# A change to a kernel

A Trainium2 kernel in raw Bass. Each change is traced through the code before it is run; then its result is given, and at the end why.

## The inputs

From the reference program:

~~~python
kernel_name = 'mk_prb_d1_jaxref_r8_3da866'
~~~

The reference program's inputs, by name, type and shape:

~~~text
L0_attn_x: float32 [16, 256, 128]
L0_attn_in_proj_w: float32 [4, 384, 128]
L0_attn_in_proj_b: float32 [4, 384]
L0_attn_out_proj_w: float32 [4, 128, 128]
L0_attn_out_proj_b: float32 [4, 128]
L0_attn_ffn1_w: float32 [4, 512, 128]
L0_attn_ffn1_b: float32 [4, 512]
L0_attn_ffn2_w: float32 [4, 128, 512]
L0_attn_ffn2_b: float32 [4, 128]
L0_attn_ln1_w: float32 [4, 128]
L0_attn_ln1_b: float32 [4, 128]
L0_attn_ln2_w: float32 [4, 128]
L0_attn_ln2_b: float32 [4, 128]
L0_attn_final_w: float32 [128]
L0_attn_final_b: float32 [128]
L0_ffn_router_prob: float32 [4, 256, 4]
L0_ffn_norm_w: float32 [128]
L0_ffn_norm_b: float32 [128]
L0_ffn_q_w: float32 [128, 128]
L0_ffn_q_b: float32 [128]
L0_ffn_k_w: float32 [128, 128]
L0_ffn_k_b: float32 [128]
L0_ffn_v_w: float32 [128, 128]
L0_ffn_v_b: float32 [128]
L0_ffn_o_w: float32 [128, 128]
L0_ffn_o_b: float32 [128]
~~~

## The kernel

This version passes the check below. Parts that the changes do not touch are left out, as marked.

~~~python
from contextlib import ExitStack
import numpy as np
import concourse.bass as bass
from concourse import mybir
F32 = mybir.dt.float32
F32R = mybir.dt.float32r
BF16 = mybir.dt.bfloat16
ALU = mybir.AluOpType
ACT = mybir.ActivationFunctionType
AX = mybir.AxisListType
P = 128
BATCH, T, D = 16, 256, 128
NT = T // P
LAYERS, FF = 4, 512
NF = FF // P
EPS = 1e-5
GROUPS = 4
# ... lines 18 to 20 left out
MAX_ROW = 127
MASKED = -1e30
A_Q, A_K, A_V, A_BV, A_BQ, A_BK, A_LNW, A_LNB, A_COLS = 0, 128, 256, 384, 512, 513, 514, 515, 516
C_O, C_BO, C_W1, C_W2, C_B2, C_LNW, C_LNB, C_B1, C_COLS = 0, 128, 256, 768, 1280, 1408, 1409, 1410, 1414
CF_COLS = 256
class Plan:
    def __init__(self, name, heads, causal, feed_forward, rounds):
        self.name, self.heads, self.causal, self.feed_forward, self.rounds = name, heads, causal, feed_forward, rounds
        self.dh = D // heads
        self.hg = heads // GROUPS
        self.scale = float(np.float32((self.dh if causal else D) ** -0.5))
        self.max_chunks = NT * self.hg // 2
# ... lines 33 to 89 stand in the diff
    eng.wait_ge(sem, value)
# ... lines 91 to 105 stand in the diff
            return ctx.enter_context(nc.sbuf_tensor(name, shape, dt))
        def ps(name, shape):
            return ctx.enter_context(nc.psum_tensor(name, shape, F32))
        def sem(name):
            return ctx.enter_context(nc.semaphore(name))
        state = sb("state", [P, BATCH, NT, D])
        rest = sb("rest", [P, BATCH, NT, D])
        wa = {"F": sb("wa_f", [P, A_COLS]), "L": sb("wa_l", [P, A_COLS])}
        wc = {"F": sb("wc_f", [P, CF_COLS]), "L": sb("wc_l", [P, C_COLS])}
# ... lines 115 to 117 left out
        qbd = {"L": sb("qbd_l", [P, 2, ENCODER.heads, T], F32R), "F": sb("qbd_f", [P, 2, EXPERT.heads, T], F32R)}
        kst = {"L": sb("kst_l", [P, 2, GROUPS, T], F32R), "F": sb("kst_f", [P, 2, GROUPS, T], F32R)}
        probs = sb("probs", [P, GROUPS, 3, 512])
        vst = {"L": sb("vst_l", [P, 2, NT, 2, 8, 32]), "F": sb("vst_f", [P, 2, NT, 1, 8, 32])}
# ... lines 122 to 133 left out
        hi = sb("hi", [P, 2, 2 * T], F32R)
        lo = sb("lo", [P, 2, 2 * T], F32R)
        negm = sb("negm", [P, 2, NT, 16])
        negt = sb("negt", [16, 2, NT, P], F32R)
        ost = sb("ost", [P, 2, 2, T])
# ... lines 139 to 147 left out
        identb = sb("identb", [P, P], BF16)
        maskf = sb("maskf", [P, 2, P])
        maskb = sb("maskb", [P, 2, P], BF16)
        masktf = sb("masktf", [P, 4, P])
        masktb = sb("masktb", [P, 4, P], BF16)
# ... lines 153 to 160 stand in the diff
        s_initv = sem("s_initv")
        s_rows = sem("s_rows")
        s_stats = sem("s_stats")
        s_mv = sem("s_mv")
        s_eps = sem("s_eps")
        s_rstd = sem("s_rstd")
        s_norm = sem("s_norm")
# ... lines 168 to 174 stand in the diff
        block = ctx.enter_context(nc.Block())
        @block.sync
        def _(sp):
# ... lines 178 to 183 left out
            for dst, src in ((wa["F"], wa_f), (wc["F"], wc_f), (fin, fin_w), (seg_rows, seg_in), (seg_cols, seg_out)):
                sp.dma_start(dst[:], src).then_inc(s_w, 16)
            sp.wait_ge(s_initv, 3)
            sp.dma_start(rq, rows_q[:, 2048:4096]).then_inc(s_rows, 16)
            def keep_parts(q, dmas, u, r, s):
                sc = split[s]
# ... lines 190 to 201 stand in the diff
                qd = qbd[plan.name][:, s].bitcast(F32).rearrange("p (g i) t -> p g i t", g=GROUPS)
                kd = kst[plan.name][:, s].bitcast(F32)
                for rep in range(3):
                    ks = sc[PARTS[1][rep]].rearrange("(g r) c t -> c r g t", g=GROUPS)[1]
                    sp.dma_start(kd[CH * rep:CH * rep + CH, :, :], ks).then_inc(q.stk[s], 16)
                    qs = sc[PARTS[0][rep]].rearrange("(g i d) c t -> c i d g t", g=GROUPS, i=plan.hg)[0]
# ... lines 208 to 267 stand in the diff
                    sp.wait_ge(s_final, 2 * m + s + 1)
                    sp.dma_start(ov[2 * m + s], fo[:, s, :, :]).then_inc(s_store[s], 16)
            for s in range(2):
                sp.wait_ge(s_store[s], 16 * BATCH // 2)
        @block.gpsimd
        def _(pool):
# ... lines 274 to 287 left out
            pool.tensor_copy(masktb[:], masktf[:]).then_inc(s_init, 1)
# ... lines 289 to 293 left out
            def inverse_deviation(q, stage, u, s):
# ... lines 295 to 297 left out
                settle(pool, passed_pool)
# ... lines 299 to 322 stand in the diff
                                last = pool.tensor_tensor(xb[:, s, t, :], state[:, bt, t, :], wc["L"][:, C_BO:C_BO + D], ALU.add)
                            last.then_inc(q.c_xb, 1)
                        else:
                            pool.wait_ge(s_norm, u + 1)
                            wait_past(pool, q.c_done, u - 1)
                            settle(pool, passed_pool)
                            pool.tensor_tensor(xb[:, s, :, :], state[:, u, :, :], rest[:, u, :, :], ALU.add)\
                                .then_inc(q.c_xb, 1)
                    elif step == "op" and plan.feed_forward:
                        inverse_deviation(q, "C", u, s)
                        wait_past(pool, q.c_done, BATCH + u - 1)
                        settle(pool, passed_pool)
                        for t in range(NT):
                            last = pool.tensor_tensor(xb2[:, s, t, :], state[:, u % BATCH, t, :], wc["L"][:, C_B2:C_B2 + D], ALU.add)
# ... lines 337 to 345 stand in the diff
            init = [0]
# ... lines 347 to 379 left out
                initial(dve.tensor_copy(kst["L"][ALIBI_ROW:P, s, :, :].rearrange("p g t -> p (g t)"), rk))
                initial(dve.tensor_copy(kst["F"][ALIBI_ROW:P, s, :, :].rearrange("p g t -> p (g t)"), rkf))
# ... lines 382 to 389 left out
            dve.wait_ge(s_w, 16 * 5)
# ... lines 391 to 396 stand in the diff
                dve.wait_ge(done, u + 1)
                settle(dve, passed_dve)
# ... lines 399 to 410 left out
            def split_queries_and_keys(plan, q, u, r, s):
                w = wa[plan.name]
                dve.wait_ge(q.a_qk, u + 1)
                wait_past(dve, q.a_lo, u - 1)
                dve.tensor_scalar(y[:, s, 0:T], dense[0][:, 0:T], w[:, A_BQ:A_BQ + 1], plan.scale, ALU.add, ALU.mult)\
                   .then_inc(q.a_y, 1)
# ... lines 417 to 424 stand in the diff
                wait_past(dve, q.b_pv, GROUPS * (u - 1))
                bias = wa[plan.name][:, A_BV:A_BV + D]
                halves = 2 if plan.causal else 1
                for h in range(halves):
                    width = D // halves
                    for t in range(NT):
                        i0 = dense[1][:, t * D + h * width:t * D + (h + 1) * width].rearrange("p (h d) -> p h d", d=plan.dh)
                        i1 = bias[:, h * width:(h + 1) * width].rearrange("p (h d) -> p h d", d=plan.dh)
# ... lines 433 to 452 stand in the diff
                dve.wait_ge(q.c_ot, u + 1)
                dve.reciprocal(rec[:, s, 0:slots], v[:, :, plan.dh]).then_inc(q.c_rec, 1)
                dve.wait_ge(q.c_rec, u + 1)
                wait_past(dve, q.c_at, u - 1)
# ... lines 457 to 469 stand in the diff
                            dve.wait_ge(q.c_done, u + 1)
# ... lines 471 to 478 stand in the diff
                        split_queries_and_keys(plan, q, u, r, s)
# ... lines 480 to 494 stand in the diff
                        if plan.feed_forward:
# ... lines 496 to 508 stand in the diff
                            dve.tensor_tensor(rest[:, bt, :, :], tmp[:, s, :, :], xb[:, s, :, :], ALU.add).then_inc(q.c_done, 1)
                    elif step == "xt2":
                        normalise(q, "C", u, s, state[:, bt])
                    elif step == "f2":
                        dve.wait_ge(q.c_f2, u + 1)
# ... lines 514 to 525 stand in the diff
            weight = fin[:, 0, :].unsqueeze(1).to_broadcast([P, NT, D])
            bias = fin[:, 1, :].unsqueeze(1).to_broadcast([P, NT, D])
            def finish(m, s):
# ... lines 529 to 534 left out
                dve.wait_ge(s_norm, BATCH + 3 * b + 1)
                dve.tensor_tensor(tmp[:, s, :, :], tmp[:, s, :, :], weight, ALU.mult).then_inc(s_norm, 1)
                dve.tensor_tensor(rest[:, b, :, :], rest[:, b, :, :], bias, ALU.add).then_inc(s_norm, 1)
                dve.wait_ge(s_norm, BATCH + 3 * b + 3)
# ... lines 539 to 544 left out
                    finish(m, s)
# ... lines 546 to 599 stand in the diff
                            if f % 2 == 0:
# ... lines 601 to 612 stand in the diff
                for k, src in enumerate(sources):
# ... lines 614 to 698 stand in the diff
                            for i in range(plan.hg):
                                if plan.causal:
                                    col, lead = i, half_ == 0 and kt == 0
                                    q0 = P * kt
                                    src = (probs[:, g[0], i // 2, (i % 2) * T:(i % 2 + 1) * T] if kt == 0 else
# ... lines 704 to 706 left out
                                else:
                                    col, lead, q0 = 2 * half_ + i, kt == 0, 0
# ... lines 709 to 743 stand in the diff
                                                 start=True, stop=True)
# ... lines 745 to 751 stand in the diff
                                                 wc["L"][:, C_W2 + f * D:C_W2 + (f + 1) * D], start=(f == 0),
# ... lines 753 to 770 stand in the diff
            pe.wait_ge(s_w, 16 * 5)
            run(EXPERT)
            pe.wait_ge(S["F"].c_done, BATCH)
# ... lines 774 to 797 left out
def kernel(**inputs):
# ... lines 799 to 806 left out
    wa, wc = [], []
# ... lines 808 to 829 left out
    for name, a in named.items():
        a = np.ascontiguousarray(a)
        arrays[f"in_{name}"] = a
        args.append(nc.dram_tensor(f"in_{name}", a.shape, mybir.dt.from_np(a.dtype), kind="ExternalInput").ap())
# ... lines 834 to 837 left out
~~~

## The check

Each version is built for the chip and then run in the instruction-level simulator with its race detector on. The run must end, and the outputs must be finite and agree with the reference within bounds. A version can fail by a data race, a semaphore race, a deadlock, NaN or inf, wrong values, a read of memory that it has not written, or a refusal by the build. The simulator fills memory that was never written with NaN and refuses most reads of bytes that still belong to an earlier tile.

## Change 1, to the kernel above

~~~diff
--- before.py
+++ after.py
@@ -33,57 +33,83 @@
         self.exp_chunks = 3 if causal else 2
         self.slot = 16 if causal else 32
         self.stack_dmas = 3 * self.hg + 3
-        self.a_jobs = {"xt": 1, "qk": 0, "v": 1}
-        self.c_jobs = {"ot": 0, "at": 1, "op": 0}
-        if feed_forward:
-            self.c_jobs.update({"xt2": 1, "f1a": 0, "f1b": 1, "f2": 0})
-    def steps(self, a=True, b=True, c=True):
-        late = [("ot", "C", 0), ("ot", "C", 1), ("at", "C", 0), ("at", "C", 1), ("op", "C", 0), ("op", "C", 1)]
+        self.units = 2 * rounds
+    def slot_steps(self, s):
+        out = [("negt", s)]
         if self.feed_forward:
-            late += [("xt2", "C", 0), ("f1", "C", 0), ("xt2", "C", 1), ("f1", "C", 1), ("f2", "C", 0), ("f2", "C", 1)]
-        if not c:
-            late = []
-        out = []
-        if b:
-            maxes = [("max", "B", s, g) for s in range(2) for g in range(GROUPS)]
-            per = -(-len(late) // 7) if late else 0
-            for k, m in enumerate(maxes):
-                out.append(m)
-                if k == 4:
-                    out.append(("negt", "B", 0))
-                out += late[:per]
-                late = late[per:]
-        out += late
-        ahead = [("ln", "A", 0), ("ln", "A", 1), ("xt", "A", 0), ("qk", "A", 0), ("xt", "A", 1), ("qk", "A", 1)]
-        behind = [[("v", "A", s), ("stack", "A", s)] for s in range(2)]
-        if not a:
-            ahead, behind = [], [[], []]
-        if not b:
-            return out + ahead + behind[0] + behind[1]
-        out += ahead[:4] + [("negt", "B", 1)] + ahead[4:]
-        order = [(s, g) for s in range(2) for g in range(GROUPS)]
-        for k, (s, g) in enumerate(order):
-            out.append(("exp", "B", s, g))
-            if k:
-                out.append(("pv", "B", *order[k - 1]))
-            if k == GROUPS:
-                out += behind[0]
-        return out + [("pv", "B", *order[-1])] + behind[1]
+            out += [("f1", s - 2), ("f2", s - 2)]
+        out.append(("ln", s + 2))
+        between = [[("ot", s - 1)], [("at", s - 1), ("xt", s + 2)], [("op", s - 1), ("qk", s + 2)],
+                   [("xt2", s - 1)] if self.feed_forward else []]
+        for g in range(GROUPS):
+            for ch in range(max(self.exp_chunks, self.max_chunks)):
+                if ch < self.exp_chunks:
+                    out.append(("exp", s, g, ch))
+                if ch < self.max_chunks:
+                    out.append(("max", s + 1, g, ch))
+            if g:
+                out.append(("pv", s, g - 1))
+            out += between[g]
+        return out + [("pv", s, GROUPS - 1), ("v", s + 2), ("stack", s + 2)]
+    def steps(self, n):
+        for step, off, *g in self.slot_steps(0) + self.slot_steps(1):
+            u = 2 * n + off
+            if not isinstance(n, int) or 0 <= u < self.units:
+                yield step, u, off % 2, n + off // 2, g, off
 EXPERT = Plan("F", 8, False, False, BATCH // 2)
 ENCODER = Plan("L", 16, True, True, LAYERS * BATCH // 2)
-class Sems:
-    NAMES = (
-        "a_stats a_mv a_eps a_rstd a_xn a_xt a_xnt a_mask a_qk a_v a_y a_hi a_lo a_vst "
-        "b_max b_red b_nt b_negt b_s b_exp b_pv "
-        "c_ost c_ot c_rec c_attn c_at c_attnt c_op c_xb c_add c_add2 c_stats c_mv c_eps c_rstd c_xn2 c_xt2 c_xn2t "
-        "c_f1 c_gelu c_f2 c_xb2 c_done wa wc wa_ok wc_ok bank0 bank1"
-    ).split()
-    BY_SLOT = "scr stk nmax".split()
-    def __init__(self, nc, ctx, plan):
-        for name in self.NAMES:
-            self.__dict__[name] = ctx.enter_context(nc.semaphore(f"{plan.name}_{name}"))
-        for name in self.BY_SLOT:
-            self.__dict__[name] = [ctx.enter_context(nc.semaphore(f"{plan.name}_{name}{s}")) for s in range(2)]
+class Semaphores:
+    def __init__(self, sem, name):
+        self.a_stats = sem(f"{name}_a_stats")
+        self.a_mv = sem(f"{name}_a_mv")
+        self.a_eps = sem(f"{name}_a_eps")
+        self.a_rstd = sem(f"{name}_a_rstd")
+        self.a_xn = sem(f"{name}_a_xn")
+        self.a_xt = sem(f"{name}_a_xt")
+        self.a_xnt = sem(f"{name}_a_xnt")
+        self.a_mask = sem(f"{name}_a_mask")
+        self.a_qk = sem(f"{name}_a_qk")
+        self.a_v = sem(f"{name}_a_v")
+        self.a_y = sem(f"{name}_a_y")
+        self.a_hi = sem(f"{name}_a_hi")
+        self.a_lo = sem(f"{name}_a_lo")
+        self.a_vst = sem(f"{name}_a_vst")
+        self.b_max = sem(f"{name}_b_max")
+        self.b_red = sem(f"{name}_b_red")
+        self.b_nt = sem(f"{name}_b_nt")
+        self.b_negt = sem(f"{name}_b_negt")
+        self.b_s = sem(f"{name}_b_s")
+        self.b_exp = sem(f"{name}_b_exp")
+        self.b_pv = sem(f"{name}_b_pv")
+        self.c_ost = sem(f"{name}_c_ost")
+        self.c_ot = sem(f"{name}_c_ot")
+        self.c_rec = sem(f"{name}_c_rec")
+        self.c_attn = sem(f"{name}_c_attn")
+        self.c_at = sem(f"{name}_c_at")
+        self.c_attnt = sem(f"{name}_c_attnt")
+        self.c_op = sem(f"{name}_c_op")
+        self.c_xb = sem(f"{name}_c_xb")
+        self.c_add = sem(f"{name}_c_add")
+        self.c_add2 = sem(f"{name}_c_add2")
+        self.c_stats = sem(f"{name}_c_stats")
+        self.c_mv = sem(f"{name}_c_mv")
+        self.c_eps = sem(f"{name}_c_eps")
+        self.c_rstd = sem(f"{name}_c_rstd")
+        self.c_xn2 = sem(f"{name}_c_xn2")
+        self.c_xt2 = sem(f"{name}_c_xt2")
+        self.c_xn2t = sem(f"{name}_c_xn2t")
+        self.c_f1 = sem(f"{name}_c_f1")
+        self.c_gelu = sem(f"{name}_c_gelu")
+        self.c_f2 = sem(f"{name}_c_f2")
+        self.c_xb2 = sem(f"{name}_c_xb2")
+        self.c_done = sem(f"{name}_c_done")
+        self.wa = sem(f"{name}_wa")
+        self.wc = sem(f"{name}_wc")
+        self.wa_ok = sem(f"{name}_wa_ok")
+        self.wc_ok = sem(f"{name}_wc_ok")
+        self.parts = [sem(f"{name}_parts{s}") for s in range(2)]
+        self.stk = [sem(f"{name}_stk{s}") for s in range(2)]
+        self.nmax = [sem(f"{name}_nmax{s}") for s in range(2)]
 def wait_past(eng, sem, value):
     if isinstance(value, int) and value <= 0:
         return
@@ -91,15 +117,13 @@
 def settle(eng, passed):
     eng.sem_inc(passed, 1)
 def rounds_of(eng, plan, body):
-    body(-1, True, False, False)
-    body(0, True, True, False)
-    body(1, True, True, True)
+    body(-1)
+    body(0)
+    body(1)
     with eng.Fori(2, plan.rounds - 1) as n:
-        body(n, True, True, True)
-    body(plan.rounds - 1, False, True, True)
-    body(plan.rounds, False, False, True)
-def round_of(stage, n):
-    return n + {"A": 1, "B": 0, "C": -1}[stage]
+        body(n)
+    body(plan.rounds - 1)
+    body(plan.rounds)
 def build(nc, x_in, wa_l, wc_l, wa_f, wc_f, fin_w, rows_q, rows_k, rows_kf, seg_in, seg_out, out):
     with ExitStack() as ctx:
         def sb(name, shape, dt=F32):
@@ -153,8 +177,8 @@
         split = nc.dram_tensor("split", [2, 2, P, 2, T], F32, kind="Internal").ap()
         dense = [ps("dense0", [P, 512]), ps("dense1", [P, 512])]
         mxp = ps("mxp", [P, 2, 512])
-        exp_ps = ps("exp_ps", [P, 2, 512])
-        pvp = ps("pvp", [P, 2, 512])
+        exp_ps = ps("exp_ps", [P, 3, 512])
+        pvp = ps("pvp", [P, 512])
         s_x = sem("s_x")
         s_w = sem("s_w")
         s_init = sem("s_init")
@@ -168,7 +192,7 @@
         s_final = sem("s_final")
         s_store = [sem(f"s_store{s}") for s in range(2)]
         passed_dve, passed_pool, passed_sp = sem("passed_dve"), sem("passed_pool"), sem("passed_sp")
-        S = {p.name: Sems(nc, ctx, p) for p in (EXPERT, ENCODER)}
+        S = {p.name: Semaphores(sem, p.name) for p in (EXPERT, ENCODER)}
         rq = hid[0:32, :, :, :].rearrange("p a b c -> p (a b c)")
         rk = y[0:32, :, :].rearrange("p a b -> p (a b)")
         rkf = ost[0:32, :, :, :].rearrange("p a b c -> p (a b c)")
@@ -190,12 +214,12 @@
                 wait_past(sp, q.stk[s], 16 * dmas * r)
                 settle(sp, passed_sp)
                 sp.wait_ge(q.a_hi, u + 1)
-                sp.dma_start(sc[0].rearrange("p c t -> p (c t)"), hi[:, s, :].bitcast(F32)).then_inc(q.scr[s], 16)
+                sp.dma_start(sc[0].rearrange("p c t -> p (c t)"), hi[:, s, :].bitcast(F32)).then_inc(q.parts[s], 16)
                 sp.wait_ge(q.a_lo, u + 1)
-                sp.dma_start(sc[1].rearrange("p c t -> p (c t)"), lo[:, s, :].bitcast(F32)).then_inc(q.scr[s], 16)
+                sp.dma_start(sc[1].rearrange("p c t -> p (c t)"), lo[:, s, :].bitcast(F32)).then_inc(q.parts[s], 16)
             def stack_queries_and_keys(plan, q, u, r, s):
                 sc = split[s]
-                sp.wait_ge(q.scr[s], 32 * (r + 1))
+                sp.wait_ge(q.parts[s], 32 * (r + 1))
                 settle(sp, passed_sp)
                 wait_past(sp, q.b_s, plan.exp_chunks * GROUPS * (u - 1))
                 settle(sp, passed_sp)
@@ -208,60 +232,62 @@
                     for i in range(plan.hg):
                         r0 = CH * rep + plan.dh * i
                         sp.dma_start(qd[r0:r0 + plan.dh, :, i, :], qs[i]).then_inc(q.stk[s], 16)
-            def steps(plan, n, a, b, c):
-                q = S[plan.name]
-                for step, stage, s, *_ in plan.steps(a, b, c):
-                    r = round_of(stage, n)
-                    u = 2 * r + s
-                    if step == "qk":
-                        keep_parts(q, plan.stack_dmas, u, r, s)
-                    elif step == "stack":
-                        stack_queries_and_keys(plan, q, u, r, s)
-                    elif step == "negt":
-                        sp.wait_ge(q.b_negt, u + 1)
-                        sp.dma_start(qbd[plan.name][MAX_ROW:MAX_ROW + 1, s, :, :].bitcast(F32),
-                                     negt[0:plan.heads, s, :, :].bitcast(F32)).then_inc(q.nmax[s], 16)
-            rounds_of(sp, EXPERT, lambda n, a, b, c: steps(EXPERT, n, a, b, c))
+            def share(plan, q, step, u, s, r):
+                if step == "qk":
+                    keep_parts(q, plan.stack_dmas, u, r, s)
+                elif step == "stack":
+                    stack_queries_and_keys(plan, q, u, r, s)
+                elif step == "negt":
+                    sp.wait_ge(q.b_negt, u + 1)
+                    sp.dma_start(qbd[plan.name][MAX_ROW:MAX_ROW + 1, s, :, :].bitcast(F32),
+                                 negt[0:plan.heads, s, :, :].bitcast(F32)).then_inc(q.nmax[s], 16)
+            def expert_round(n):
+                for step, u, s, r, *_ in EXPERT.steps(n):
+                    share(EXPERT, S["F"], step, u, s, r)
+            rounds_of(sp, EXPERT, expert_round)
             q, per = S["L"], BATCH // 2
             sp.dma_start(wa["L"][:], wa_l[0]).then_inc(q.wa, 16)
             sp.wait_ge(S["F"].c_done, BATCH)
             sp.wait_ge(q.wa, 16)
-            def encoder_round(n, a=True, b=True, c=True):
-                if a:
-                    sp.sem_inc(q.wa_ok, 1)
-                if c:
-                    sp.sem_inc(q.wc_ok, 1)
-                steps(ENCODER, n, a, b, c)
+            def load_a(layer):
+                sp.wait_ge(q.a_vst, BATCH * layer)
+                settle(sp, passed_sp)
+                sp.dma_start(wa["L"][:], wa_l[layer]).then_inc(q.wa, 16)
+                sp.wait_ge(q.wa, 16 * (layer + 1))
+                settle(sp, passed_sp)
             def load_c(layer):
                 sp.wait_ge(q.c_done, BATCH * (layer + 1))
                 settle(sp, passed_sp)
                 sp.dma_start(wc["L"][:], wc_l[layer]).then_inc(q.wc, 16)
                 sp.wait_ge(q.wc, 16 * (layer + 1))
                 settle(sp, passed_sp)
-            def load_a(layer):
-                sp.wait_ge(q.a_vst, BATCH * layer)
-                settle(sp, passed_sp)
-                sp.dma_start(wa["L"][:], wa_l[layer]).then_inc(q.wa, 16)
-                sp.wait_ge(q.wa, 16 * (layer + 1))
-                settle(sp, passed_sp)
-            def layer_rounds(layer, last):
+            def encoder_round(n, first_of=None):
+                sp.sem_inc(q.wa_ok, 1)
+                for step, u, s, r, *_ in ENCODER.steps(n):
+                    share(ENCODER, q, step, u, s, r)
+                    if step == "negt":
+                        if first_of is not None and s == 1:
+                            load_c(first_of)
+                        sp.sem_inc(q.wc_ok, 1)
+            def layer_rounds(layer, last=False):
                 with sp.Fori(1, per - 1) as j:
                     encoder_round(per * layer + j)
                 if not last:
                     load_a(layer + 1)
-                encoder_round(per * layer + per - 1, a=not last)
-            encoder_round(-1, b=False, c=False)
-            encoder_round(0, c=False)
-            load_c(0)
-            layer_rounds(0, False)
+                encoder_round(per * layer + per - 1)
+            encoder_round(-1)
+            encoder_round(0, first_of=0)
+            encoder_round(1)
+            with sp.Fori(2, per - 1) as j:
+                encoder_round(j)
+            load_a(1)
+            encoder_round(per - 1)
             with sp.Fori(1, LAYERS - 1) as layer:
-                encoder_round(per * layer)
-                load_c(layer)
-                layer_rounds(layer, False)
-            encoder_round(per * (LAYERS - 1))
-            load_c(LAYERS - 1)
-            layer_rounds(LAYERS - 1, True)
-            encoder_round(per * LAYERS, a=False, b=False)
+                encoder_round(per * layer, first_of=layer)
+                layer_rounds(layer)
+            encoder_round(per * (LAYERS - 1), first_of=LAYERS - 1)
+            layer_rounds(LAYERS - 1, last=True)
+            sp.sem_inc(q.wc_ok, 1)
             ov = out.rearrange("b (t p) d -> b p t d", p=P)
             with sp.Fori(0, BATCH // 2) as m:
                 for s in range(2):
@@ -299,24 +325,21 @@
                 pool.tensor_scalar(veps[:, k, s, :], mv[:, k, s, :, 1], EPS, None, ALU.add).then_inc(eps, 1)
                 pool.wait_ge(eps, u + 1)
                 pool.tensor_tensor(rstd[:, k, s, :], veps[:, k, s, :], half[:, 0:NT], ALU.pow).then_inc(done, 1)
-            def steps(plan, n, a, b, c):
+            def steps(plan, n):
                 q = S[plan.name]
-                for step, stage, s, *g in plan.steps(a, b, c):
-                    r = round_of(stage, n)
-                    u = 2 * r + s
+                for step, u, s, r, g, _ in plan.steps(n):
                     if step == "ln":
                         inverse_deviation(q, "A", u, s)
                     elif step == "qk":
                         pool.wait_ge(q.a_hi, u + 1)
-                        wait_past(pool, q.scr[s], 32 * r)
+                        wait_past(pool, q.parts[s], 32 * r)
                         pool.tensor_tensor(lo[:, s, :], y[:, s, :], hi[:, s, :].bitcast(F32), ALU.subtract)\
                             .then_inc(q.a_lo, 1)
                     elif step == "ot":
                         if plan.causal:
                             bt = u % BATCH
                             pool.wait_ge(q.c_done, u + 1)
-                            if s == 0:
-                                pool.wait_ge(q.wc_ok, n)
+                            pool.wait_ge(q.wc_ok, u + 2)
                             wait_past(pool, q.c_add, u - 1)
                             settle(pool, passed_pool)
                             for t in range(NT):
@@ -337,9 +360,9 @@
                         last.then_inc(q.c_xb2, 1)
             inverse_deviation_of_all(1)
             pool.wait_ge(s_w, 16 * 5)
-            rounds_of(pool, EXPERT, lambda n, a, b, c: steps(EXPERT, n, a, b, c))
+            rounds_of(pool, EXPERT, lambda n: steps(EXPERT, n))
             pool.wait_ge(S["F"].c_done, BATCH)
-            rounds_of(pool, ENCODER, lambda n, a, b, c: steps(ENCODER, n, a, b, c))
+            rounds_of(pool, ENCODER, lambda n: steps(ENCODER, n))
             inverse_deviation_of_all(2)
         @block.vector
         def _(dve):
@@ -391,6 +414,7 @@
             def statistics(q, stage, u, s, source):
                 k = "AC".index(stage)
                 done, ready = (q.a_stats, q.a_mv) if stage == "A" else (q.c_stats, q.c_mv)
+                settle(dve, passed_dve)
                 for t in range(NT):
                     last = dve.bn_stats(stats[:, k, s, t, :], source[:, t, :])
                 last.then_inc(done, 1)
@@ -417,8 +441,7 @@
                 dve.tensor_scalar(y[:, s, T:2 * T], dense[0][:, T:2 * T], w[:, A_BK:A_BK + 1], None, ALU.add)\
                    .then_inc(q.a_y, 1)
                 dve.wait_ge(q.a_y, 2 * (u + 1))
-                dve.sem_inc(q.bank0, 1)
-                wait_past(dve, q.scr[s], 32 * r)
+                wait_past(dve, q.parts[s], 32 * r)
                 dve.tensor_copy(hi[:, s, :], y[:, s, :]).then_inc(q.a_hi, 1)
             def place_values(plan, q, u, s):
                 dve.wait_ge(q.a_v, u + 1)
@@ -433,20 +456,17 @@
                         o = vst[plan.name][:, s, t, h, :, plan.slot * h:plan.slot * h + plan.dh]
                         last = dve.tensor_tensor(o, i0, i1, ALU.add)
                 last.then_inc(q.a_vst, 1)
-                dve.wait_ge(q.a_vst, u + 1)
-                dve.sem_inc(q.bank1, 1)
-            def maxima(plan, q, u, s, g):
-                for ch in range(plan.max_chunks):
-                    c = GROUPS * plan.max_chunks * u + plan.max_chunks * g + ch
-                    qt, pair = ch % NT, ch // NT
-                    dve.wait_ge(q.b_max, c + 1)
-                    if g == 0 and ch == 0:
-                        wait_past(dve, q.b_nt, u - 1)
-                    keys = P if plan.causal and qt == 0 else T
-                    h0 = plan.hg * g + 2 * pair
-                    dve.tensor_reduce(negm[:, s, qt, h0:h0 + 2],
-                                      mxp[:, ch % 2, :].rearrange("p (h t) -> p h t", h=2)[:, :, 0:keys],
-                                      AX.X, ALU.max, negate=True).then_inc(q.b_red, 1)
+            def maxima(plan, q, u, s, g, ch):
+                c = plan.max_chunks * (GROUPS * u + g) + ch
+                qt, pair = ch % NT, ch // NT
+                dve.wait_ge(q.b_max, c + 1)
+                if g == 0 and ch == 0:
+                    wait_past(dve, q.b_nt, u - 1)
+                keys = P if plan.causal and qt == 0 else T
+                h0 = plan.hg * g + 2 * pair
+                dve.tensor_reduce(negm[:, s, qt, h0:h0 + 2],
+                                  mxp[:, ch % 2, :].rearrange("p (h t) -> p h t", h=2)[:, :, 0:keys],
+                                  AX.X, ALU.max, negate=True).then_inc(q.b_red, 1)
             def divide_by_sums(plan, q, u, s):
                 slots = P // plan.slot * 4
                 v = dense[0][:, :].rearrange("p (a c) -> p a c", c=plan.slot)
@@ -457,13 +477,9 @@
                 r = rec[:, s, 0:slots].unsqueeze(2).to_broadcast([P, slots, plan.dh])
                 o = attn[:, s, :, :].rearrange("p t (a d) -> p (t a) d", d=plan.dh)
                 dve.tensor_tensor(o, v[:, :, 0:plan.dh], r, ALU.mult).then_inc(q.c_attn, 1)
-                dve.wait_ge(q.c_attn, u + 1)
-                dve.sem_inc(q.bank0, 1)
-            def steps(plan, n, a, b, c):
+            def steps(plan, n):
                 q = S[plan.name]
-                for step, stage, s, *g in plan.steps(a, b, c):
-                    r = round_of(stage, n)
-                    u = 2 * r + s
+                for step, u, s, r, g, _ in plan.steps(n):
                     bt = u % BATCH if plan.causal else u
                     if step == "ln":
                         if plan.causal:
@@ -471,8 +487,10 @@
                         else:
                             dve.wait_ge(s_norm, u + 1)
                         statistics(q, "A", u, s, state[:, bt])
+                    elif step == "xt":
                         normalise(q, "A", u, s, state[:, bt])
-                    elif step == "xt" and not plan.causal:
+                        if plan.causal:
+                            continue
                         dve.wait_ge(q.a_xnt, u + 1)
                         dve.tensor_tensor(xnt[:, 0, s, :], xnt[:, 0, s, :], seg_rows[:], ALU.mult).then_inc(q.a_mask, 1)
                     elif step == "qk":
@@ -480,15 +498,13 @@
                     elif step == "v":
                         place_values(plan, q, u, s)
                     elif step == "max":
-                        maxima(plan, q, u, s, g[0])
+                        maxima(plan, q, u, s, *g)
                     elif step == "ot":
                         divide_by_sums(plan, q, u, s)
                     elif step == "at" and not plan.causal:
                         dve.wait_ge(q.c_at, u + 1)
                         wait_past(dve, q.c_op, u - 1)
                         dve.tensor_tensor(attnt[:, s, :], dense[1][:, 0:T], seg_rows[:], ALU.mult).then_inc(q.c_attnt, 1)
-                        dve.wait_ge(q.c_attnt, u + 1)
-                        dve.sem_inc(q.bank1, 1)
                     elif step == "op":
                         projected = dense[0][:, 0:T].rearrange("p (t d) -> p t d", t=NT)
                         dve.wait_ge(q.c_op, u + 1)
@@ -496,13 +512,11 @@
                             dve.wait_ge(q.c_xb, u + 1)
                             dve.tensor_tensor(state[:, bt, :, :], projected, xb[:, s, :, :], ALU.add).then_inc(q.c_add, 1)
                             dve.wait_ge(q.c_add, u + 1)
-                            dve.sem_inc(q.bank0, 1)
                             statistics(q, "C", u, s, state[:, bt])
                         else:
                             bias = wc["F"][:, C_BO:C_BO + D].unsqueeze(1).to_broadcast([P, NT, D])
                             dve.tensor_tensor(tmp[:, s, :, :], projected, bias, ALU.add).then_inc(q.c_add, 1)
                             dve.wait_ge(q.c_add, u + 1)
-                            dve.sem_inc(q.bank0, 1)
                             dve.tensor_tensor(tmp[:, s, :, :], tmp[:, s, :, :], seg_cols[:], ALU.mult).then_inc(q.c_add2, 1)
                             dve.wait_ge(q.c_add2, u + 1)
                             dve.wait_ge(q.c_xb, u + 1)
@@ -514,12 +528,10 @@
                         dve.wait_ge(q.c_xb2, u + 1)
                         dve.tensor_tensor(state[:, bt, :, :], dense[0][:, 0:T].rearrange("p (t d) -> p t d", t=NT),
                                           xb2[:, s, :, :], ALU.add).then_inc(q.c_done, 1)
-                        dve.wait_ge(q.c_done, BATCH + u + 1)
-                        dve.sem_inc(q.bank0, 1)
-            rounds_of(dve, EXPERT, lambda n, a, b, c: steps(EXPERT, n, a, b, c))
+            rounds_of(dve, EXPERT, lambda n: steps(EXPERT, n))
             dve.wait_ge(S["F"].c_done, BATCH)
             dve.memset(rec[:, 0, 0:1], 0.0).then_inc(S["L"].c_done, BATCH)
-            rounds_of(dve, ENCODER, lambda n, a, b, c: steps(ENCODER, n, a, b, c))
+            rounds_of(dve, ENCODER, lambda n: steps(ENCODER, n))
             dve.wait_ge(S["L"].c_done, BATCH * (LAYERS + 1))
             stats_of_all(state, 2)
             dve.wait_ge(s_rstd, 2)
@@ -546,54 +558,42 @@
         @block.scalar
         def _(act):
             act.wait_ge(s_w, 16 * 5)
-            def steps(plan, n, a, b, c):
+            def steps(plan, n):
                 q = S[plan.name]
-                for step, stage, s, *g in plan.steps(a, b, c):
-                    r = round_of(stage, n)
-                    u = 2 * r + s
+                for step, u, s, r, g, _ in plan.steps(n):
                     if step == "xt":
                         w = wa[plan.name]
                         act.wait_ge(q.a_xt, u + 1)
                         wait_past(act, q.a_v, u - 1)
                         act.activation(xnt[:, 0, s, :], dense[1][:, 0:T], ACT.Identity, bias=w[:, A_LNB:A_LNB + 1],
                                        scale=w[:, A_LNW:A_LNW + 1]).then_inc(q.a_xnt, 1)
-                        act.wait_ge(q.a_xnt, u + 1)
-                        act.sem_inc(q.bank1, 1)
                     elif step == "negt":
                         act.wait_ge(q.b_nt, u + 1)
                         wait_past(act, q.nmax[s], 16 * r)
                         act.activation(negt[0:plan.heads, s, :, :],
                                        dense[1][0:plan.heads, 0:T].rearrange("p (t c) -> p t c", t=NT),
                                        ACT.Copy).then_inc(q.b_negt, 1)
-                        act.wait_ge(q.b_negt, u + 1)
-                        act.sem_inc(q.bank1, 1)
                     elif step == "exp":
-                        G = GROUPS * u + g[0]
-                        wait_past(act, q.b_pv, G - GROUPS + 1)
-                        for ch in range(plan.exp_chunks):
-                            e = plan.exp_chunks * G + ch
-                            act.wait_ge(q.b_s, e + 1)
-                            bank = (plan.exp_chunks * (GROUPS * s + g[0]) + ch) % 2
-                            act.activation(probs[:, g[0], ch, :], exp_ps[:, bank, :], ACT.Exp).then_inc(q.b_exp, 1)
+                        G, ch = GROUPS * u + g[0], g[1]
+                        if ch == 0:
+                            wait_past(act, q.b_pv, G - GROUPS + 1)
+                        act.wait_ge(q.b_s, plan.exp_chunks * G + ch + 1)
+                        act.activation(probs[:, g[0], ch, :], exp_ps[:, ch, :], ACT.Exp).then_inc(q.b_exp, 1)
                     elif step == "pv" and g[0] == GROUPS - 1:
                         act.wait_ge(q.b_pv, GROUPS * (u + 1))
                         wait_past(act, q.c_ot, u - 1)
-                        act.activation(ost[:, s, :, :].rearrange("p r t -> p (r t)"), pvp[:, s, :], ACT.Copy)\
+                        act.activation(ost[:, s, :, :].rearrange("p r t -> p (r t)"), pvp[:, :], ACT.Copy)\
                            .then_inc(q.c_ost, 1)
                     elif step == "at" and plan.causal:
                         act.wait_ge(q.c_at, u + 1)
                         wait_past(act, q.c_op, u - 1)
                         act.activation(attnt[:, s, :], dense[1][:, 0:T], ACT.Copy).then_inc(q.c_attnt, 1)
-                        act.wait_ge(q.c_attnt, u + 1)
-                        act.sem_inc(q.bank1, 1)
                     elif step == "xt2":
                         w = wc["L"]
                         act.wait_ge(q.c_xt2, u + 1)
                         wait_past(act, q.c_f1, 2 * (u - 1))
                         act.activation(xnt[:, 1, s, :], dense[1][:, 0:T], ACT.Identity, bias=w[:, C_LNB:C_LNB + 1],
                                        scale=w[:, C_LNW:C_LNW + 1]).then_inc(q.c_xn2t, 1)
-                        act.wait_ge(q.c_xn2t, u + 1)
-                        act.sem_inc(q.bank1, 1)
                     elif step == "f1":
                         wait_past(act, q.c_f2, u - 1)
                         for f in range(NF):
@@ -601,12 +601,9 @@
                                 act.wait_ge(q.c_f1, 2 * u + f // 2 + 1)
                             act.activation(hid[:, s, f, :], dense[f // 2][:, (f % 2) * T:(f % 2 + 1) * T], ACT.Gelu,
                                            bias=wc["L"][:, C_B1 + f:C_B1 + f + 1]).then_inc(q.c_gelu, 1)
-                            if f % 2:
-                                act.wait_ge(q.c_gelu, NF * u + f + 1)
-                                act.sem_inc((q.bank0, q.bank1)[f // 2], 1)
-            rounds_of(act, EXPERT, lambda n, a, b, c: steps(EXPERT, n, a, b, c))
+            rounds_of(act, EXPERT, lambda n: steps(EXPERT, n))
             act.wait_ge(S["F"].c_done, BATCH)
-            rounds_of(act, ENCODER, lambda n, a, b, c: steps(ENCODER, n, a, b, c))
+            rounds_of(act, ENCODER, lambda n: steps(ENCODER, n))
         @block.tensor
         def _(pe):
             def transposes(out_bank, sources, done):
@@ -614,85 +611,80 @@
                     width = src.shape[0]
                     last = pe.transpose(out_bank[0:src.shape[1], k * width:(k + 1) * width], src, ident[:, :])
                 last.then_inc(done, 1)
-            def steps(plan, n, a, b, c, before):
+            def steps(plan, n, read):
                 q = S[plan.name]
-                jobs = [0, 0]
-                def dense_free(bank):
-                    wait_past(pe, (q.bank0, q.bank1)[bank], before[bank] + jobs[bank])
-                    jobs[bank] += 1
-                for step, stage, s, *g in plan.steps(a, b, c):
-                    r = round_of(stage, n)
-                    u = 2 * r + s
+                def dense_job(bank, sem, count, unit_offset):
+                    if read[bank] is not None:
+                        before, per_round, constant = read[bank]
+                        pe.wait_ge(before, per_round * n + constant)
+                    read[bank] = (sem, 2 * count, count * (unit_offset + 1))
+                for step, u, s, r, g, off in plan.steps(n):
                     if step == "xt":
-                        if plan.causal and s == 0:
+                        if plan.causal:
                             pe.wait_ge(q.wa_ok, n + 2)
                         pe.wait_ge(q.a_xn, u + 1)
-                        dense_free(1)
+                        dense_job(1, q.a_xnt, 1, off)
                         transposes(dense[1], [xn[:, 0, s, t, :] for t in range(NT)], q.a_xt)
                     elif step == "qk":
                         w = wa[plan.name]
                         pe.wait_ge(q.a_xnt if plan.causal else q.a_mask, u + 1)
-                        dense_free(0)
+                        dense_job(0, q.a_y, 2, off)
                         for k, col in enumerate((A_Q, A_K)):
                             last = pe.matmul(dense[0][:, k * T:(k + 1) * T], w[:, col:col + D], xnt[:, 0, s, :],
                                              start=True, stop=True)
                         last.then_inc(q.a_qk, 1)
                     elif step == "v":
                         w = wa[plan.name]
-                        dense_free(1)
+                        dense_job(1, q.a_vst, 1, off)
                         for t in range(NT):
                             last = pe.matmul(dense[1][:, t * D:(t + 1) * D], xnt[:, 0, s, t * P:(t + 1) * P],
                                              w[:, A_V:A_V + D], start=True, stop=True)
                         last.then_inc(q.a_v, 1)
                     elif step == "max":
-                        if g[0] == 0:
+                        ch = g[1]
+                        if g == [0, 0]:
                             pe.wait_ge(q.stk[s], 16 * plan.stack_dmas * (r + 1))
-                        for ch in range(plan.max_chunks):
-                            cc = plan.max_chunks * (GROUPS * u + g[0]) + ch
-                            wait_past(pe, q.b_red, cc - 1)
-                            qt, pair = ch % NT, ch // NT
-                            for k in range(2):
-                                h = plan.hg * g[0] + 2 * pair + k
-                                last = pe.matmul(mxp[:, ch % 2, k * T:(k + 1) * T],
-                                                 qbd[plan.name][0:MAX_ROW, s, h, qt * P:(qt + 1) * P],
-                                                 kst[plan.name][0:MAX_ROW, s, g[0], :],
-                                                 start=(k == 0), stop=True, skip_group_check=True)
-                            if plan.causal:
-                                o = mxp[:, ch % 2, :].rearrange("p (h t) -> p h t", h=2)[:, :, qt * P:(qt + 1) * P]
-                                last = pe.matmul(o, identb[:, :], maskb[:, :, :], start=False, stop=True,
-                                                 skip_group_check=True)
-                            last.then_inc(q.b_max, 1)
+                        wait_past(pe, q.b_red, plan.max_chunks * (GROUPS * u + g[0]) + ch - 1)
+                        qt, pair = ch % NT, ch // NT
+                        for k in range(2):
+                            h = plan.hg * g[0] + 2 * pair + k
+                            last = pe.matmul(mxp[:, ch % 2, k * T:(k + 1) * T],
+                                             qbd[plan.name][0:MAX_ROW, s, h, qt * P:(qt + 1) * P],
+                                             kst[plan.name][0:MAX_ROW, s, g[0], :],
+                                             start=(k == 0), stop=True, skip_group_check=True)
+                        if plan.causal:
+                            o = mxp[:, ch % 2, :].rearrange("p (h t) -> p h t", h=2)[:, :, qt * P:(qt + 1) * P]
+                            last = pe.matmul(o, identb[:, :], maskb[:, :, :], start=False, stop=True,
+                                             skip_group_check=True)
+                        last.then_inc(q.b_max, 1)
                     elif step == "negt":
                         pe.wait_ge(q.b_red, GROUPS * plan.max_chunks * (u + 1))
-                        dense_free(1)
+                        dense_job(1, q.b_negt, 1, off)
                         transposes(dense[1], [negm[:, s, t, 0:plan.heads] for t in range(NT)], q.b_nt)
                     elif step == "exp":
-                        if g[0] == 0:
+                        ch, h0 = g[1], plan.hg * g[0]
+                        if g == [0, 0]:
                             pe.wait_ge(q.nmax[s], 16 * (r + 1))
-                        for ch in range(plan.exp_chunks):
-                            e = plan.exp_chunks * (GROUPS * u + g[0]) + ch
-                            wait_past(pe, q.b_exp, e - 1)
-                            bank = (plan.exp_chunks * (GROUPS * s + g[0]) + ch) % 2
-                            h0 = plan.hg * g[0]
-                            if not plan.causal:
-                                kt, rhs = ch, qbd["F"][:, s, h0:h0 + 2, :]
-                            elif ch < 2:
-                                kt, rhs = 0, qbd["L"][:, s, h0 + 2 * ch:h0 + 2 * ch + 2, :]
-                            else:
-                                kt, rhs = 1, qbd["L"][:, s, h0:h0 + 4, P:T]
-                            last = pe.matmul(exp_ps[:, bank, :], kst[plan.name][:, s, g[0], kt * P:(kt + 1) * P], rhs,
-                                             start=True, stop=True, skip_group_check=True)
-                            if plan.causal:
-                                heads = 4 if kt else 2
-                                o = exp_ps[:, bank, :].rearrange("p (h t) -> p h t", h=heads)[:, :, 0:P]
-                                last = pe.matmul(o, identb[:, :], masktb[:, 0:heads, :], start=False, stop=True,
-                                                 skip_group_check=True)
-                            last.then_inc(q.b_s, 1)
+                        wait_past(pe, q.b_exp, plan.exp_chunks * (GROUPS * u + g[0] - 1) + ch + 1)
+                        if not plan.causal:
+                            kt, rhs = ch, qbd["F"][:, s, h0:h0 + 2, :]
+                        elif ch < 2:
+                            kt, rhs = 0, qbd["L"][:, s, h0 + 2 * ch:h0 + 2 * ch + 2, :]
+                        else:
+                            kt, rhs = 1, qbd["L"][:, s, h0:h0 + 4, P:T]
+                        last = pe.matmul(exp_ps[:, ch, :], kst[plan.name][:, s, g[0], kt * P:(kt + 1) * P], rhs,
+                                         start=True, stop=True, skip_group_check=True)
+                        if plan.causal:
+                            heads = 4 if kt else 2
+                            o = exp_ps[:, ch, :].rearrange("p (h t) -> p h t", h=heads)[:, :, 0:P]
+                            last = pe.matmul(o, identb[:, :], masktb[:, 0:heads, :], start=False, stop=True,
+                                             skip_group_check=True)
+                        last.then_inc(q.b_s, 1)
                     elif step == "pv":
                         G = GROUPS * u + g[0]
                         if g[0] == 0:
                             pe.wait_ge(q.a_vst, u + 1)
-                            wait_past(pe, q.c_ost, u - 1)
+                            wait_past(pe, q.c_ost, u)
                         pe.wait_ge(q.b_exp, plan.exp_chunks * (G + 1))
                         region, half_ = g[0] // 2, g[0] % 2
                         for kt in range(NT):
@@ -709,35 +701,35 @@
                                     src = probs[:, g[0], kt, i * T:(i + 1) * T]
                                     v = vst["F"][:, s, kt, 0, 4 * region + col, :]
                                     fin_ = kt == NT - 1
-                                last = pe.matmul(pvp[32 * col:32 * col + 32, s, region * T + q0:(region + 1) * T], v, src,
+                                last = pe.matmul(pvp[32 * col:32 * col + 32, region * T + q0:(region + 1) * T], v, src,
                                                  start=lead, stop=fin_, skip_group_check=True,
                                                  tile_position=(0, 32 * col))
                         last.then_inc(q.b_pv, 1)
                     elif step == "ot":
-                        if plan.causal and s == 0:
-                            pe.wait_ge(q.wc_ok, n)
                         pe.wait_ge(q.c_ost, u + 1)
-                        dense_free(0)
+                        dense_job(0, q.c_attn, 1, off)
                         transposes(dense[0], [ost[:, s, r, t * P:(t + 1) * P] for t in range(NT) for r in range(2)], q.c_ot)
                     elif step == "at":
                         pe.wait_ge(q.c_attn, u + 1)
-                        dense_free(1)
+                        dense_job(1, q.c_attnt, 1, off)
                         transposes(dense[1], [attn[:, s, t, :] for t in range(NT)], q.c_at)
                     elif step == "op":
+                        if plan.causal:
+                            pe.wait_ge(q.wc_ok, u + 2)
                         pe.wait_ge(q.c_attnt, u + 1)
-                        dense_free(0)
+                        dense_job(0, q.c_add, 1, off)
                         for t in range(NT):
                             last = pe.matmul(dense[0][:, t * D:(t + 1) * D], attnt[:, s, t * P:(t + 1) * P],
                                              wc[plan.name][:, C_O:C_O + D], start=True, stop=True)
                         last.then_inc(q.c_op, 1)
                     elif step == "xt2":
                         pe.wait_ge(q.c_xn2, u + 1)
-                        dense_free(1)
+                        dense_job(1, q.c_xn2t, 1, off)
                         transposes(dense[1], [xn[:, 1, s, t, :] for t in range(NT)], q.c_xt2)
                     elif step == "f1":
                         pe.wait_ge(q.c_xn2t, u + 1)
                         for k in range(2):
-                            dense_free(k)
+                            dense_job(k, q.c_gelu, NF, off)
                             for f in range(2 * k, 2 * k + 2):
                                 last = pe.matmul(dense[k][:, (f % 2) * T:(f % 2 + 1) * T],
                                                  wc["L"][:, C_W1 + f * P:C_W1 + (f + 1) * P], xnt[:, 1, s, :],
@@ -745,7 +737,7 @@
                             last.then_inc(q.c_f1, 1)
                     elif step == "f2":
                         pe.wait_ge(q.c_gelu, NF * (u + 1))
-                        dense_free(0)
+                        dense_job(0, q.c_done, 1, off + BATCH)
                         for t in range(NT):
                             for f in range(NF):
                                 last = pe.matmul(dense[0][:, t * D:(t + 1) * D], hid[:, s, f, t * P:(t + 1) * P],
@@ -753,18 +745,12 @@
                                                  stop=(f == NF - 1))
                         last.then_inc(q.c_f2, 1)
             def run(plan):
-                def jobs(bank, a, b, c):
-                    return 2 * (a * list(plan.a_jobs.values()).count(bank) + b * bank
-                                + c * list(plan.c_jobs.values()).count(bank))
-                def body(n, a, b, c):
-                    if isinstance(n, int):
-                        kinds = [(True, False, False), (True, True, False)] + [(True, True, True)] * (plan.rounds - 2)
-                        kinds += [(False, True, True)]
-                        before = [sum(jobs(k, *x) for x in kinds[:n + 1]) for k in range(2)]
-                    else:
-                        before = [jobs(k, True, False, False) + jobs(k, True, True, False)
-                                  + (n - 1) * jobs(k, True, True, True) for k in range(2)]
-                    steps(plan, n, a, b, c, before)
+                read = [None, None]
+                def body(n):
+                    steps(plan, n, read)
+                    for k in range(2):
+                        before, per_round, constant = read[k]
+                        read[k] = (before, per_round, constant - per_round)
                 rounds_of(pe, plan, body)
             pe.wait_ge(s_init, 10)
             pe.wait_ge(s_initv, init_count)
~~~

### Trace

1. Hunks in order.
- Plan: job tables go; `slot_steps`, `steps(n)` and `units` come.
- `Semaphores`: `bank0`/`bank1` go, `scr` becomes `parts`.
- `rounds_of`: bodies take only n.
- PSUM: `exp_ps` 2 to 3 banks, `pvp` 2 to 1.
- SP: `load_c` moves behind the s=1 `negt`; `wc_ok` is counted per unit.
- Pool: `ot` waits `wc_ok` u+2.
- DVE: `settle` in `statistics`; `normalise` moves to `xt`; `maxima` goes per chunk; bank counts go.
- ACT: `exp` per chunk, one `pvp`, bank counts go.
- PE: `dense_job`, per-chunk `max`/`exp`, new waits on `c_ost`, `wa_ok`, `wc_ok`.

2. Does the generator cover each unit once? `u = 2 * n + off`, off from -2 to 3. Round -1 keeps only off 2 and 3: A steps of u=0 and 1, and `max` of u=0 (slot 1, off 2), after `stack` of u=0 in slot 0. Round 0 has `negt`, `exp`, `pv` of 0 and 1, and `ot`, `at`, `op`, `xt2` of 0. Round 1 has f1 of u=0 (off -2) and every step. A symbolic n is unfiltered; the largest is rounds-2, giving 2·rounds-1, the last unit. Round `rounds` keeps off -2 and -1 only. Slot `off % 2` and round `n + off // 2` are right for -1: slot 1, round n-1.

3. PSUM size: dense 2, mxp 2, `exp_ps` 3, `pvp` 1 make eight 2 KiB banks, or 16 KiB per partition, which the Trainium skill's PSUM page gives as the whole memory. Equality fits, and no tensor was added.

4. `dense_job` stores `(sem, 2 * count, count * (unit_offset + 1))`, so in its own round the wait is count·(2n+off+1) = count·(u+1). After each body the constant drops by `per_round`. For `qk` off 3 in round 1: a_y 4·1+8 = 12, unit 5 being the sixth; in round 2, 4·2+4 = 12, the same. Is the loop trace valid on later trips? Its first wait comes from body(1). Last on bank 0 is `qk` off 3 and on bank 1 `v` off 3, in body(1) and in the loop body alike. After round -1 neither entry is None, so the unpack in `run` works.

5. Does each named semaphore really follow the bank's read? xt: `a_xnt` by ACT; qk: two `a_y`; v: `a_vst`; negt: `b_negt`; ot: `c_attn`, after reciprocal and multiply; at: `c_attnt`; op: `c_add`; xt2: `c_xn2t`; f2: `c_done`, with the memset's 16, hence `off + BATCH`. f1 waits NF·(u+1) gelus, more than needed for bank 0, but the next users (f2 and `at`) come after all four on ACT. Each count is attached to the reading instruction, so PE's write and another engine's read do not meet in a bank.

6. `exp_ps`: chunk ch waits `b_exp` at chunks·(G-1)+ch+1, the previous group's same chunk. G=0, ch=2, chunks 3: value 0, skipped. G=1, ch=0: 1. Correct, and F touches only banks 0 and 1. ACT overwrites `probs[g]` after `b_pv` G-3, the previous unit's pv of that group; chunks 1 and 2 follow it on ACT.

7. `pvp` now has one bank. Can unit 1 overwrite unit 0 before it is copied? PE at g 0 has `wait_past(pe, q.c_ost, u)`: unit 1 needs 1, which ACT's copy posts. ACT reaches that copy at the end of slot u; PE needs it in the next slot after exp of g 1, so no cycle. A `start` of region 1 clears bits only over finished region 0 data in its quadrant.

8. `mxp`: chunk cc waits `b_red` ≥ cc-1, so cc-2 has been reduced. The chunk counts are 4 (L) and 2 (F), even, so `ch % 2` alternates across groups. `negt` waits for all chunks of u, and u+1's `max` starts only behind it.

9. `wc_ok`: after `negt` of u it is u+1. `op` and pool's `ot` of u need u+2, posted behind `negt` of u+1, in the same slot. Unit 15 needs 17, posted in round 8 slot 0 before any load. Unit 16 needs 18, posted after `load_c(1)`. Unit 63 needs 65: 64 increments plus the closing `sp.sem_inc(q.wc_ok, 1)`.

10. Does `load_c(1)` deadlock? It needs `c_done` 32, f2 of unit 15, which is slot 1 of round 8 (off -1), behind `negt` of 17. That DMA is issued before the load. f1 and f2 of 15 need ACT's xt2 and pool's xb2 from slot 0, no later SP work. All readers of old `wc` (gelu bias, W1, W2 and C_B2 among them) precede that `c_done`; xt2 of 16 reads after PE's gated `op`.

11. `wa_ok`: n+2 increments by the start of round n. `load_a(1)` stands before round 7, whose A units are 16 and 17, and waits `a_vst` 16, unit 15's v at the end of round 6. SP has already issued round 6's stacks, so that wait can end. The last layer's rounds 25 to 30 are symbolic and 31 is filtered.

12. Cycles within a slot: PE runs negt, f1, f2, then exp/max and pv group by group with ot, at, xt, op, qk and xt2 among them, then v. PE's xt needs DVE's normalise, which needs pool's `ln`, placed first in the slot. PE's xt2 needs pool's `op` work, which needs DVE's statistics, before it in both orders. SP's `stack` of u waits for exps of u-2, which end in that slot before `stack`; `max` of u is in the next slot. Apart from the wait in `load_c`, traced in step 10, each edge points backward in the common order.

13. Removed self-waits: `rec` is rewritten at u+2 only after `c_ot` u+2, and PE passed `c_attn` of u through `dense_job` first. `vst` is ordered by `b_pv`; `hid` by `c_f2`; `state` statistics still wait `c_done` or `c_add`, now with a `settle`. DVE's `hi` copy keeps both its waits, `a_y` and `parts`.

14. Lines 295 to 297 and 399 to 410 (waits in `inverse_deviation` and `normalise`) are left out. The order of statistics u, normalise u, statistics u+2 on DVE is unchanged, so nothing printed disturbs them.

15. Weighing: no fault was met. The riskiest new accesses are the single `pvp`, closed by `wait_past(pe, q.c_ost, u)`, and the moved weight load, closed by `pe.wait_ge(q.wc_ok, u + 2)`. The forecast is a pass, with residual doubt in the left-out waits.

Verdict before the run: it passes the check (chance of passing: 85 in 100).

### Result

The version passed the check.

## Why change 1 passed

A near version read memory that it had not written, or went out of bounds:

~~~text
RuntimeError: Attempt to read data for sbuf tensor wc_l (id: 11) accessed memory that's uninitialized
~~~

From that version to this one:

~~~diff
--- before.py
+++ after.py
@@ -340,5 +340,5 @@
                             bt = u % BATCH
                             pool.wait_ge(q.c_done, u + 1)
-                            pool.wait_ge(q.wc_ok, u + 1)
+                            pool.wait_ge(q.wc_ok, u + 2)
                             wait_past(pool, q.c_add, u - 1)
                             settle(pool, passed_pool)
@@ -716,5 +716,5 @@
                     elif step == "op":
                         if plan.causal:
-                            pe.wait_ge(q.wc_ok, u + 1)
+                            pe.wait_ge(q.wc_ok, u + 2)
                         pe.wait_ge(q.c_attnt, u + 1)
                         dense_job(0, q.c_add, 1, off)
~~~

The easiest break is the first read of the encoder's `wc["L"]`. The code's counts decide it. SP runs `sp.sem_inc(q.wc_ok, 1)` after every `negt`, but calls `load_c(first_of)` only when `s == 1`.

In `encoder_round(0, first_of=0)` the `negt` of unit 0 raises `wc_ok` to 1 before any load. The `negt` of unit 1 is followed by `load_c(0)`, which waits for its DMA, and only then does `wc_ok` become 2. `pool.wait_ge(q.wc_ok, u + 2)` and the same wait on PE therefore hold unit 0 until the weights are there.

The near version waited for `u + 1`, which is 1 for unit 0 and is met before the load. Its message says that `wc_l` was read uninitialized. The message does not name the reader. It is likely Pool's `ot`, which adds `wc["L"][:, C_BO:C_BO + D]`: its other printed wait, `c_done` of at least 1, is already met by the memset's 16. PE's `op` was exposed to the same early count.

At unit 16, `u + 1` is 17, posted before `load_c(1)`, so a later layer could have used old weights (not run). With `u + 2` it is 18, posted after that load.

On a chip. No chip run of this version is shown, and a pass in the simulator leaves that open.

The trace in hindsight. The forecast was right. Step 9 decided it, with `after `negt` of u it is u+1` and unit 16 needing 18 after `load_c(1)`. It did not run unit 0, the case that the near version broke; there the count needed is 2, after `load_c(0)`.

Step 13 is false in "`state` statistics still wait `c_done` or `c_add`": the EXPERT's first statistics wait `dve.wait_ge(s_norm, u + 1)`. Nothing hangs on it.

Step 14 rested on the left-out waits in `inverse_deviation` and `normalise`. The pass settles that doubt for the simulated run only.

To carry over. When a weight load moves inside a round and its ready count becomes per unit, work out the count for the first unit and for the first unit of a later layer, and check that each value is posted only after the load's completion wait.
